# A change to a kernel

A Trainium2 kernel in raw Bass. Each change is traced through the code before it is run; then its result is given, and at the end why.

## The inputs

The reference program's inputs, by name, type and shape:

~~~text
x: float32 [32, 128, 128]
cond_256: float32 [32, 32]
L0_cond_Wq: float32 [128, 128]
L0_cond_Wk: float32 [128, 128]
L0_cond_Wv: float32 [128, 128]
L0_cond_Wo: float32 [128, 128]
L0_cond_g1w: float32 [128, 32]
L0_cond_g1b: float32 [128]
L0_cond_b1w: float32 [128, 32]
L0_cond_b1b: float32 [128]
L0_cond_g2w: float32 [128, 32]
L0_cond_g2b: float32 [128]
L0_cond_b2w: float32 [128, 32]
L0_cond_b2b: float32 [128]
L0_cond_gate_w: float32 [512, 128]
L0_cond_hid_w: float32 [512, 128]
L0_cond_out_w: float32 [128, 512]
~~~

## The kernel

This version passes the check below. Parts that the changes do not touch are left out, as marked.

~~~python
from contextlib import ExitStack
import concourse.bass as bass
from concourse import mybir
ALU = mybir.AluOpType
ACT = mybir.ActivationFunctionType
AX = mybir.AxisListType
F32 = mybir.dt.float32
F32R = mybir.dt.float32r
BF16 = mybir.dt.bfloat16
EPS = 1e-6
def bass_cond_transformer_block(
    nc: bass.Bass,
# ... lines 13 to 20 left out
):
    L, B, D = x.shape
    DT = cond.shape[0]
    H = 16
    DH = D // H
    HC = ffn_out_w.shape[1]
    NB = 4
    G = B // NB
    W = NB * L
    HALVES = 2
    HH = H // HALVES
    HQ = 4
    BEATS = 2 * NB
    BW = HALVES * HQ * L
    WIN = 2
    PB = NB // WIN
    PW = PB * L
    PIECES = WIN * HC
    VW = 32
    VROW = HH * VW + DH
    DEN = HALVES * DH
# ... lines 42 to 48 stand in the diff
    SHIFT = RAW_ROWS
    STK = 16 * 2 * len(Q_PART)
# ... lines 51 to 63 stand in the diff
            return ctx.enter_context(nc.sbuf_tensor(name, shape, dt))
        def bank(name, width=512):
            return ctx.enter_context(nc.psum_tensor(name, [128, width], F32))
        def sem(name):
            return ctx.enter_context(nc.semaphore(name))
# ... lines 69 to 71 left out
        attn_w_s = sb("attn_w_s", [D, 4, D])
        ffn_in_s = sb("ffn_in_s", [D, 2, HC * 128])
        ffn_out_s = sb("ffn_out_s", [128, HC, D])
        qk_hi = sb("qk_hi", [D, 2, D], F32R)
        qk_lo = sb("qk_lo", [D, 2, D], F32R)
        ffn_hi = sb("ffn_hi", [D, 2, HC * 128], F32R)
        ffn_lo = sb("ffn_lo", [D, 2, HC * 128], F32R)
# ... lines 79 to 96 stand in the diff
        ks = [sb(f"ks{u}", [128, HH, W], BF16) for u in range(NBUF)]
        va = [sb(f"va{u}", [L, NB, HALVES * VROW]) for u in range(NBUF)]
        nmax = [sb(f"nmax{u}", [L, 128]) for u in range(2)]
# ... lines 100 to 113 left out
        th = sb("th", [128, 2, PW])
        gated = sb("gated", [128, PW])
        hT = sb("hT", [128, PIECES, PW])
        resid = sb("resid", [L, 2, NB, D])
        score = bank("score", BW)
        raw = bank("raw", BW)
        pv = bank("pv")
        tok = bank("tok")
        ffn = bank("ffn")
        proj = bank("proj")
        s_x = [sem("s_xin0"), sem("s_xin1")]
        s_xrest = sem("s_xrest")
        s_modw, s_modb, s_attnw = sem("s_modw"), sem("s_modb"), sem("s_attnw")
        s_ffnin, s_ffnout = sem("s_ffnin"), sem("s_ffnout")
        s_stack = [sem(f"s_stack{u}") for u in range(NBUF)]
        s_shiftrow = [sem(f"s_shiftrow{u}") for u in range(NBUF)]
# ... lines 130 to 135 stand in the diff
        s_modp, s_mod, s_whi, s_wlo = sem("s_modp"), sem("s_mod"), sem("s_whi"), sem("s_wlo")
        s_sq1 = sem("s_sq1")
        s_ms1, s_inv1, s_xs1, s_xt1, s_xn1, s_hi1, s_lo1 = (sem("s_ms1"), sem("s_inv1"), sem("s_xs1"), sem("s_xt1"),
                                                            sem("s_xn1"), sem("s_hi1"), sem("s_lo1"))
        s_v, s_va = sem("s_v"), sem("s_va")
        s_q, s_qhi, s_qrest, s_qmid, s_qlo = sem("s_q"), sem("s_qhi"), sem("s_qrest"), sem("s_qmid"), sem("s_qlo")
        s_k, s_khi, s_krest, s_kmid, s_klo = sem("s_k"), sem("s_khi"), sem("s_krest"), sem("s_kmid"), sem("s_klo")
        s_raw, s_max, s_maxT, s_shi, s_slo = sem("s_raw"), sem("s_max"), sem("s_maxT"), sem("s_shi"), sem("s_slo")
        s_score, s_exp, s_pv, s_ot, s_tr2, s_rden = (sem("s_score"), sem("s_exp"), sem("s_pv"), sem("s_ot"),
                                                     sem("s_tr2"), sem("s_rden"))
        s_o, s_oTp, s_oT, s_wo, s_x1 = sem("s_o"), sem("s_oTp"), sem("s_oT"), sem("s_wo"), sem("s_x1")
        s_ms2, s_inv2, s_xs2, s_xt2, s_xn2, s_hi2, s_lo2 = (sem("s_ms2"), sem("s_inv2"), sem("s_xs2"), sem("s_xt2"),
                                                            sem("s_xn2"), sem("s_hi2"), sem("s_lo2"))
        s_up, s_tanh, s_gated, s_h, s_y, s_resid, s_fin = (sem("s_up"), sem("s_tanh"), sem("s_gated"), sem("s_h"),
                                                           sem("s_y"), sem("s_resid"), sem("s_fin"))
        def buf(g):
            return g % NBUF
        def stacked(g):
            return STK * (g // NBUF + 1)
        def shifted(g):
            return 32 * (g // NBUF + 1)
        def tile_rows(e, n):
            return slice(HALF_ROWS * e, HALF_ROWS * e + n)
        def batch_cols(t):
# ... lines 160 to 172 stand in the diff
            return bass.ds(g * W + w * PB * D, PB * D)
        block = ctx.enter_context(nc.Block())
        @block.sync
        def _(sp):
            def stack_rows(g, dst, parts, part_of, part, ready):
                sp.wait_ge(ready, g + 1)
# ... lines 179 to 185 stand in the diff
                             shift[:, i, :]).then_inc(s_shiftrow[buf(g)], 16)
            def store(g, w):
                sp.wait_ge(s_fin, WIN * g + w + 1)
                sp.dma_start(out.rearrange("l b d -> l (b d)")[:, window_cols(g, w)],
                             x_s[:, window_cols(g, w)]).then_inc(s_out, 16)
            def stack(g):
                if g >= NBUF:
                    sp.wait_ge(s_score, BEATS * (g - NBUF + 1))
                else:
                    sp.wait_ge(s_zeroq[g], 1)
                    sp.wait_ge(s_zerok[g], 1)
                    sp.wait_ge(s_ones, 1)
                    for i in range(2):
                        sp.dma_start(ks[g][SHIFT + i::HALF_ROWS, :, :].rearrange("p h w -> p (h w)"),
                                     ones[:]).then_inc(s_onerows[g], 16)
                stack_rows(g, ks, kp, K_PART, 0, s_khi)
# ... lines 202 to 208 stand in the diff
            sp.dma_start(mod_b_s[:], mod_b).then_inc(s_modb, 16)
            sp.dma_start(attn_w_s[:], attn_w).then_inc(s_attnw, 16)
            sp.dma_start(x_s[:, W:2 * W], x_cols[:, W:2 * W]).then_inc(s_x[1], 16)
# ... lines 212 to 224 stand in the diff
        def _(pe):
            def split_product(dst, w_hi, w_lo, v_hi, v_lo):
# ... lines 227 to 270 stand in the diff
            def b_maxT(g):
                pe.wait_ge(s_max, BEATS * (g + 1))
                if g == 0:
                    pe.wait_ge(s_nmax0, 2)
                pe.transpose(pv[:, 3 * L:4 * L], nmax[g % 2][:], ident[:]).then_inc(s_maxT, 1)
            def c_score(g, t):
                if t == 0:
                    pe.wait_ge(s_shiftrow[buf(g)], shifted(g))
                    if g < NBUF:
                        pe.wait_ge(s_onerows[g], 32)
                if t % 2 == 0:
                    pe.wait_ge(s_xn1, min(NB * (g + 3) + 2 + t // 2, NB * G))
                if BEATS * g + t > 0:
# ... lines 284 to 291 left out
            def c_pv(g, t, T):
# ... lines 293 to 299 left out
                for e in range(HALVES):
                    for j in range(HQ):
                        at = e * HH * VW + (HQ * (t % 2) + j) * VW
                        mm = pe.matmul(pv[VW * j:VW * j + VW, (t % 2) * L:(t % 2 + 1) * L],
                                       va[buf(g)][:, t // 2, at:at + VW], p_s[:, (BEATS * g + t) % PBUF, pair_cols(e, j)],
                                       start=(e == 0), stop=(e == HALVES - 1))
                mm.then_inc(s_pv, 1)
            def c_tr2(g, i):
# ... lines 308 to 310 left out
                for r in range(2):
                    mm = pe.transpose(tok[:, r * L:(r + 1) * L], ot_s[:, i % 2, r * L:(r + 1) * L], ident[:])
                mm.then_inc(s_tr2, 1)
            def c_tro(g, i):
                pe.wait_ge(s_o, NB * g + i + 1)
                pe.transpose(tok[:, 2 * L:3 * L], o_s[:], ident[:]).then_inc(s_oTp, 1)
            def c_wo(g, i):
                pe.wait_ge(s_oT, NB * g + i + 1)
                pe.matmul(tok[:, 3 * L:4 * L], oT_s[:], attn_w_s[:, 3, :], start=True, stop=True).then_inc(s_wo, 1)
            def d_xt2(g, i, T):
                pe.wait_ge(s_xs2, NB * g + i + 1)
                for f, n in due(T, OT, NB, 2):
                    pe.wait_ge(s_ot, NB * f + n + 1)
                pe.transpose(pv[:, 2 * L:3 * L], xs2[:, i, :], ident[:]).then_inc(s_xt2, 1)
            def d_gate_up(g, p):
                w, ch = divmod(p, HC)
                if g == 0 and p == 0:
# ... lines 328 to 345 stand in the diff
                        pe.wait_ge(s_fin, WIN * g + 1)
                pe.wait_ge(s_h, PIECES * g + HC * w + 2 * half + 2)
                for ch in (2 * half, 2 * half + 1):
                    for b in range(PB):
                        mm = pe.matmul(proj[:, b * D:(b + 1) * D], hT[:, HC * w + ch, b * L:(b + 1) * L],
                                       ffn_out_s[:, ch, :], start=(ch == 0 and b == 0), stop=(ch == HC - 1),
                                       skip_group_check=True)
                mm.then_inc(s_y, 1)
            pe.wait_ge(s_modw, 32)
            for i in range(4):
                mm = pe.matmul(tok[:, i * B:(i + 1) * B], mod_w_s[:, i, :], cond_s[:], start=True, stop=True)
# ... lines 357 to 387 stand in the diff
                for g, i in due(T, TR2, NB, 2):
                    c_tr2(g, i)
        @block.scalar
        def _(act):
            def a_mean(g):
                act.wait_ge(s_xrest, 16)
                act.wait_ge(s_inv1, g)
                for b in range(NB):
                    act.activation(sqx[:, b, :], x_s[:, bass.ds(g * W + b * D, D)], ACT.Square, scale=float(D) ** -0.5,
# ... lines 397 to 406 stand in the diff
                act.wait_ge(s_v, g + 1)
                if g < NBUF:
                    act.wait_ge(s_va0[g], 3)
                else:
                    act.wait_ge(s_pv, BEATS * (g - NBUF + 1))
# ... lines 412 to 425 stand in the diff
                if n >= PBUF:
                    act.wait_ge(s_pv, n - PBUF + 1)
                act.activation(p_s[:, n % PBUF, :], score[:], ACT.Exp, scale=SCALE).then_inc(s_exp, 1)
            def c_ot(g, i):
                act.wait_ge(s_pv, BEATS * g + 2 * i + 2)
                if NB * g + i >= 2:
                    act.wait_ge(s_tr2, NB * g + i - 1)
                act.activation(ot_s[:, i % 2, :], pv[:, 0:2 * L], ACT.Copy).then_inc(s_ot, 1)
            def c_oT(g, i):
# ... lines 435 to 437 left out
                act.activation(oT_s[:], tok[:, 2 * L:3 * L], ACT.Copy).then_inc(s_oT, 1)
            def d_norm(g, i):
# ... lines 440 to 442 left out
                act.activation(xn2[:, i, :], pv[:, 2 * L:3 * L], ACT.Identity,
                               scale=mod[:, 2, bass.ds(g * NB + i, 1)],
                               bias=mod[:, 3, bass.ds(g * NB + i, 1)]).then_inc(s_xn2, 1)
            def d_tanh(g, p):
                n = PIECES * g + p
                if n == 0:
                    act.wait_ge(s_table, 1)
# ... lines 450 to 456 stand in the diff
            act.activation(th[:, 0, 0:NB], mhalf[:], ACT.Exp).then_inc(s_table, 1)
            act.wait_ge(s_modp, 1)
            act.wait_ge(s_modb, 16)
            for i in range(4):
# ... lines 461 to 492 stand in the diff
                dve.wait_ge(s_x[g], 16)
                dve.wait_ge(s_inv1, g)
                for b in range(NB):
                    xb = x_s[:, bass.ds(g * W + b * D, D)]
                    dve.scalar_tensor_tensor(out=sqx[:, b, :], in0=xb, scalar=1.0 / D, in1=xb,
                                             op0=ALU.mult, op1=ALU.mult, accum_out=sq1[:, b:b + 1]).then_inc(s_sq1, 1)
            def a_hi(g, n):
                dve.wait_ge(s_xn1, NB * g + 2 * n + 2)
                if n == 0 and g > 0:
# ... lines 502 to 513 stand in the diff
                    if g == 0:
                        dve.wait_ge(s_nmax0, 2)
                    if g >= 2:
# ... lines 517 to 523 stand in the diff
                if g > 0:
                    dve.wait_ge(s_shiftrow[buf(g - 1)], shifted(g - 1))
                dve.tensor_copy(shift[:, 0, :], pv[0:H * NB, 3 * L:4 * L]).then_inc(s_shi, 1)
                dve.wait_ge(s_shi, g + 1)
                dve.tensor_tensor(shift[:, 1, :], pv[0:H * NB, 3 * L:4 * L], shift[:, 0, :],
                                  ALU.subtract).then_inc(s_slo, 1)
            def c_norm(g, i):
                n = NB * g + i
                dve.wait_ge(s_tr2, n + 1)
                heads = tok[:, 0:2 * L].rearrange("l (q v) -> l q v", v=VW)
                dve.reciprocal(rden[:].rearrange("l (q e) -> l q e", e=HALVES),
                               heads[:, :, DEN:DEN + HALVES]).then_inc(s_rden, 1)
# ... lines 536 to 554 left out
            def d_hi(g, i):
                dve.wait_ge(s_xn2, NB * g + i + 1)
                if g > 0:
                    dve.wait_ge(s_up, PIECES * (g - 1) + HC * (i // PB + 1))
                    dve.wait_ge(s_lo2, NB * (g - 1) + i + 1)
                dve.tensor_copy(xn2_hi[:, i, :], xn2[:, i, :]).then_inc(s_hi2, 1)
            def d_hidden(g, p):
                n = PIECES * g + p
                w, ch = divmod(p, HC)
# ... lines 564 to 575 stand in the diff
                dve.wait_ge(s_resid, WIN * g + w + 1)
# ... lines 577 to 625 stand in the diff
        def _(pool):
            def a_inv(g):
                pool.wait_ge(s_sq1, NB * (g + 1))
                pool.tensor_scalar(ms1[:], sq1[:], EPS, None, ALU.add).then_inc(s_ms1, 1)
                pool.wait_ge(s_ms1, g + 1)
                if g > 0:
                    pool.wait_ge(s_xs1, g)
# ... lines 633 to 654 stand in the diff
                if n > 0:
                    pool.wait_ge(s_xs2, n)
                pool.tensor_tensor(inv2[:, i:i + 1], ms2[:, i:i + 1], mhalf[:, 0:1], ALU.pow).then_inc(s_inv2, 1)
            def d_scale(g, i):
# ... lines 659 to 661 left out
                pool.tensor_tensor(xs2[:, i, :], x1[:, i, :], inv2[:, i:i + 1].to_broadcast([L, D]),
                                   ALU.mult).then_inc(s_xs2, 1)
            def d_lo(g, i):
                pool.wait_ge(s_hi2, NB * g + i + 1)
                if g > 0:
                    pool.wait_ge(s_up, PIECES * (g - 1) + HC * (i // PB + 1))
                pool.tensor_tensor(xn2_lo[:, i, :], xn2[:, i, :], xn2_hi[:, i, :].bitcast(F32),
                                   ALU.subtract).then_inc(s_lo2, 1)
            def d_resid(g, w):
                pool.wait_ge(s_x1, NB * g + PB * (w + 1))
                if g > 1:
                    pool.wait_ge(s_fin, WIN * (g - 2) + w + 1)
                pool.tensor_tensor(resid[:, g % 2, PB * w:PB * (w + 1), :], x1[:, PB * w:PB * (w + 1), :],
                                   x_s[:, window_cols(g, w)].rearrange("l (b d) -> l b d", b=PB),
# ... lines 676 to 687 stand in the diff
            zero_keys(0)
            pool.wait_ge(s_mhalf, 1)
            a_inv(0)
# ... lines 691 to 722 stand in the diff
           L0_cond_b1b, L0_cond_g2w, L0_cond_g2b, L0_cond_b2w, L0_cond_b2b, L0_cond_gate_w, L0_cond_hid_w,
           L0_cond_out_w):
# ... lines 725 to 727 left out
    heads, dim = 16, 128
    x, cond = np.asarray(x), np.asarray(cond_256)
    wq, wk, wv, wo = (np.asarray(w) for w in (L0_cond_Wq, L0_cond_Wk, L0_cond_Wv, L0_cond_Wo))
    def half_dim_head(w):
        return w.reshape(2, heads // 2, dim // heads, dim).transpose(0, 2, 1, 3).reshape(dim, dim)
    def pair_rows(w):
        return w.reshape(2, 2, heads // 4, dim // heads, dim).transpose(1, 2, 0, 3, 4).reshape(dim, dim)
# ... lines 735 to 747 left out
    batch, length, _ = x.shape
# ... lines 749 to 752 left out
~~~

## The check

Each version is built for the chip and then run in the instruction-level simulator with its race detector on. The run must end, and the outputs must be finite and agree with the reference within bounds. A version can fail by a data race, a semaphore race, a deadlock, NaN or inf, wrong values, a read of memory that it has not written, or a refusal by the build. The simulator fills memory that was never written with NaN and refuses most reads of bytes that still belong to an earlier tile.

## Change 1, to the kernel above

~~~diff
--- before.py
+++ after.py
@@ -42,7 +42,7 @@
     PARTS = 3
     Q_PART = [0, 0, 0, 1, 1, 2]
     K_PART = [0, 1, 2, 0, 1, 0]
-    NBUF = 4
+    NBUF = 3
     PBUF = 3
     HALF_ROWS = 64
     RAW_ROWS = 62
@@ -51,13 +51,14 @@
     SCALE = float(DH) ** -0.5
     assert D == 128 and L == 128 and W == 512 and B % (2 * NB) == 0 and H * DH == D and HC == 4
     MEAN, XT1, HI1 = -28, -27, -20
-    VALUE, KEY, QUERY = -19, -19, -18
+    VALUE, KEY, QUERY = -11, -19, -18
     STACK = -17
     RAW, MAXT = -11, -3
     PV = 1
     OT, TR2, NORM, TRO, WO, X1, INV2, XT2, HI2, RESID = 2, 2, 2, 3, 3, 4, 5, 6, 7, 6
     FFN, OUT, FINAL = 10, 15, 17
-    FIRST, LAST = MEAN, BEATS * (G - 1) + FINAL + HC
+    LAST = BEATS * (G - 1) + FINAL + HC
+    SPREAD = BEATS * (G - 1) + MAXT + 1 - FFN
     ctx = ExitStack()
     with ctx:
         def sb(name, shape, dt=F32):
@@ -79,18 +80,19 @@
         mod = sb("mod", [D, 4, B])
         ident = sb("ident", [128, 128])
         mhalf = sb("mhalf", [128, NB])
+        zero = sb("zero", [128, 1])
         ones = sb("ones", [H * NB, L], BF16)
         x_s = sb("x_s", [L, B * D])
         sqx = sb("sqx", [L, NB, D])
         sq1 = sb("sq1", [L, NB])
         ms1 = sb("ms1", [L, NB])
         inv1 = sb("inv1", [L, NB])
-        xs1 = sb("xs1", [L, NB, D])
-        xn1 = sb("xn1", [D, 2, NB, L])
+        xs1 = sb("xs1", [L, 2, NB, D])
+        xn1 = sb("xn1", [D, 3, NB, L])
         xn1_hi = sb("xn1_hi", [D, W], F32R)
         xn1_lo = sb("xn1_lo", [D, W], F32R)
-        qp = sb("qp", [D, PARTS, W], BF16)
-        kp = sb("kp", [D, PARTS, W], BF16)
+        qp = sb("qp", [D, 2, PARTS, W], BF16)
+        kp = sb("kp", [D, 2, PARTS, W], BF16)
         q_rest = sb("q_rest", [D, W])
         k_rest = sb("k_rest", [D, W])
         qs = [sb(f"qs{u}", [128, HH, W], BF16) for u in range(NBUF)]
@@ -130,6 +132,7 @@
         s_out = sem("s_out")
         s_ident0, s_ident, s_mhalf, s_nmax0, s_ones, s_table = (sem("s_ident0"), sem("s_ident"), sem("s_mhalf"),
                                                                 sem("s_nmax0"), sem("s_ones"), sem("s_table"))
+        s_zero = sem("s_zero")
         s_va0 = [sem(f"s_va0{u}") for u in range(NBUF)]
         s_onerows = [sem(f"s_onerows{u}") for u in range(NBUF)]
         s_zeroq, s_zerok = [sem(f"s_zeroq{u}") for u in range(NBUF)], [sem(f"s_zerok{u}") for u in range(NBUF)]
@@ -160,13 +163,25 @@
             return slice((t // 2) * L, (t // 2) * L + L)
         def pair_cols(e, j):
             return slice((e * HQ + j) * L, (e * HQ + j + 1) * L)
-        def due(T, first, n=1, every=1):
+        def due(T, first, n=1, every=1, since=0, floor=0):
             out = []
-            for i in range(n):
-                g, off = divmod(T - first - every * i, BEATS)
-                if off == 0 and 0 <= g < G:
-                    out.append((g, i))
+            for g in range(since, G):
+                for i in range(n):
+                    if T == max(BEATS * g + first + every * i, floor):
+                        out.append((g, i))
             return out
+        def early(g, b):
+            return g == 2 or (g == 3 and b < 2)
+        def xt1_dst(g, b):
+            return tok[:, 0:L] if early(g, b) else score[:, (b % 2) * 512:(b % 2) * 512 + L]
+        def raw_dst(g, t):
+            return score if g == 0 and t % 2 else raw
+        def key_dst(g):
+            return ffn if g == 1 else proj
+        def query_dst(g):
+            return ffn if g == 0 else proj
+        def ffn_dst(n):
+            return ffn[:] if n < SPREAD else (raw[:, 0:512], raw[:, 512:1024], ffn[:])[(n - SPREAD) % 3]
         def scores_in(T):
             return T if 0 <= T < BEATS * G else None
         def window_cols(g, w):
@@ -179,7 +194,7 @@
                 for r in range(len(part_of)):
                     if part_of[r] == part:
                         sp.dma_start(dst[buf(g)][r::DH, :, :].rearrange("p h w -> p (h w)"),
-                                     parts[:, part, :]).then_inc(s_stack[buf(g)], 16)
+                                     parts[:, g % 2, part, :]).then_inc(s_stack[buf(g)], 16)
             def shift_row(g, i, ready):
                 sp.wait_ge(ready, g + 1)
                 sp.dma_start(qs[buf(g)][SHIFT + i::HALF_ROWS, :, :].rearrange("p h w -> p (h w)"),
@@ -202,7 +217,8 @@
                 stack_rows(g, qs, qp, Q_PART, 0, s_qhi)
                 stack_rows(g, ks, kp, K_PART, 1, s_kmid)
                 stack_rows(g, ks, kp, K_PART, 2, s_klo)
-                stack_rows(g, qs, qp, Q_PART, 1, s_qmid)
+                if g > 0:
+                    stack_rows(g, qs, qp, Q_PART, 1, s_qmid)
                 stack_rows(g, qs, qp, Q_PART, 2, s_qlo)
             x_cols = x.rearrange("l b d -> l (b d)")
             sp.dma_start(x_s[:, 0:W], x_cols[:, 0:W]).then_inc(s_x[0], 16)
@@ -212,13 +228,17 @@
             sp.dma_start(ffn_in_s[:], ffn_in_w).then_inc(s_ffnin, 16)
             sp.dma_start(ffn_out_s[:], ffn_out_w).then_inc(s_ffnout, 16)
             sp.dma_start(x_s[:, 2 * W:], x_cols[:, 2 * W:]).then_inc(s_xrest, 16)
-            for T in range(FIRST, LAST + 1):
+            stack(0)
+            stack(1)
+            shift_row(0, 0, s_shi)
+            shift_row(0, 1, s_slo)
+            for T in range(LAST + 1):
                 for g, w in due(T, FINAL, WIN, HC):
                     store(g, w)
-                for g, _ in due(T, MAXT):
+                for g, _ in due(T, MAXT, since=1):
                     shift_row(g, 0, s_shi)
                     shift_row(g, 1, s_slo)
-                for g, _ in due(T, STACK):
+                for g, _ in due(T, STACK, since=2, floor=QUERY + 2 * BEATS + 5):
                     stack(g)
             sp.wait_ge(s_out, 16 * WIN * G)
         @block.tensor
@@ -227,44 +247,59 @@
                 pe.matmul(dst, w_hi, v_hi, start=True, stop=False)
                 pe.matmul(dst, w_hi, v_lo, start=False, stop=False)
                 return pe.matmul(dst, w_lo, v_hi, start=False, stop=True)
-            def a_transpose(g, b, T):
+            def a_transpose(g, b, T=None):
                 pe.wait_ge(s_xs1, g + 1)
-                if scores_in(T) is not None:
-                    pe.wait_ge(s_exp, T + 1)
+                if T is not None:
+                    if scores_in(T) is not None:
+                        pe.wait_ge(s_exp, T + 1)
+                elif early(g, b):
+                    pe.wait_ge(s_xn1, NB * g + b)
                 elif NB * g + b > 1:
                     pe.wait_ge(s_xn1, NB * g + b - 1)
-                at = (b % 2) * 512
-                pe.transpose(score[:, at:at + L], xs1[:, b, :], ident[:]).then_inc(s_xt1, 1)
+                pe.transpose(xt1_dst(g, b), xs1[:, g % 2, b, :], ident[:]).then_inc(s_xt1, 1)
             def a_values(g):
                 pe.wait_ge(s_xn1, NB * (g + 1))
-                if g > NBUF:
-                    pe.wait_ge(s_fin, WIN * (g - NBUF))
-                if g > 0:
-                    pe.wait_ge(s_qrest, g)
+                if g == 0:
+                    pe.wait_ge(s_attnw, 16)
+                    pe.wait_ge(s_krest, 1)
                 else:
-                    pe.wait_ge(s_attnw, 16)
+                    pe.wait_ge(s_qrest, max(g + 1, 3))
+                if g > 3:
+                    pe.wait_ge(s_fin, WIN * (g - 3))
                 for b in range(NB):
-                    mm = pe.matmul(proj[:, b * L:(b + 1) * L], xn1[:, g % 2, b, :], attn_w_s[:, 2, :],
+                    mm = pe.matmul(proj[:, b * L:(b + 1) * L], xn1[:, g % 3, b, :], attn_w_s[:, 2, :],
                                    start=True, stop=True)
                 mm.then_inc(s_v, 1)
             def a_key(g):
-                pe.wait_ge(s_va, g + 1)
                 pe.wait_ge(s_lo1, 2 * (g + 1))
                 if g == 0:
                     pe.wait_ge(s_wlo, 1)
-                split_product(proj[:], qk_hi[:, 1, :], qk_lo[:, 1, :], xn1_hi[:], xn1_lo[:]).then_inc(s_k, 1)
+                elif g == 1:
+                    pe.wait_ge(s_qrest, 1)
+                else:
+                    pe.wait_ge(s_qrest, g)
+                    pe.wait_ge(s_va, g if g > 2 else 1)
+                split_product(key_dst(g)[:], qk_hi[:, 1, :], qk_lo[:, 1, :], xn1_hi[:], xn1_lo[:]).then_inc(s_k, 1)
             def a_query(g):
-                pe.wait_ge(s_krest, g + 1)
-                split_product(proj[:], qk_hi[:, 0, :], qk_lo[:, 0, :], xn1_hi[:], xn1_lo[:]).then_inc(s_q, 1)
+                if g == 1:
+                    pe.wait_ge(s_va, 1)
+                elif g > 1:
+                    pe.wait_ge(s_krest, g + 1)
+                split_product(query_dst(g)[:], qk_hi[:, 0, :], qk_lo[:, 0, :], xn1_hi[:], xn1_lo[:]).then_inc(s_q, 1)
             def b_raw(g, t):
                 if t == 0:
                     pe.wait_ge(s_stack[buf(g)], stacked(g))
-                if BEATS * g + t > 0:
+                if g == 0:
+                    if t == 1:
+                        pe.wait_ge(s_xn1, 2 * NB)
+                    if t >= 2:
+                        pe.wait_ge(s_max, t - 1)
+                else:
                     pe.wait_ge(s_max, BEATS * g + t)
                 for j in range(HQ):
                     for e in range(HALVES):
                         h8 = HQ * (t % 2) + j
-                        mm = pe.matmul(raw[:, pair_cols(e, j)],
+                        mm = pe.matmul(raw_dst(g, t)[:, pair_cols(e, j)],
                                        qs[buf(g)][tile_rows(e, RAW_ROWS), h8, batch_cols(t)],
                                        ks[buf(g)][tile_rows(e, RAW_ROWS), h8, batch_cols(t)], start=True, stop=True)
                 mm.then_inc(s_raw, 1)
@@ -328,18 +363,24 @@
                     pe.wait_ge(s_wlo, 2)
                 if ch == 0:
                     pe.wait_ge(s_lo2, NB * g + PB * (w + 1))
-                if PIECES * g + p > 0:
-                    pe.wait_ge(s_h, PIECES * g + p)
+                n = PIECES * g + p
+                if 0 < n < SPREAD:
+                    pe.wait_ge(s_h, n)
+                elif SPREAD <= n < SPREAD + 2:
+                    pe.wait_ge(s_max, BEATS * G)
+                elif n >= SPREAD + 2:
+                    pe.wait_ge(s_h, n - 2)
                 cs = slice(ch * 128, ch * 128 + 128)
                 hi, lo = (x[:, PB * w:PB * (w + 1), :].rearrange("d b l -> d (b l)") for x in (xn2_hi, xn2_lo))
-                split_product(ffn[:, 0:PW], ffn_hi[:, 0, cs], ffn_lo[:, 0, cs], hi, lo)
-                split_product(ffn[:, PW:2 * PW], ffn_hi[:, 1, cs], ffn_lo[:, 1, cs], hi, lo).then_inc(s_up, 1)
+                split_product(ffn_dst(n)[:, 0:PW], ffn_hi[:, 0, cs], ffn_lo[:, 0, cs], hi, lo)
+                split_product(ffn_dst(n)[:, PW:2 * PW], ffn_hi[:, 1, cs], ffn_lo[:, 1, cs], hi, lo).then_inc(s_up, 1)
             def d_out(g, w, half):
                 if g == 0 and w == 0 and half == 0:
                     pe.wait_ge(s_ffnout, 16)
                 if half == 0:
                     if w == 0:
-                        pe.wait_ge(s_qrest, min(g + NBUF + 1, G))
+                        pe.wait_ge(s_qrest, min(g + 5, G))
+                        pe.wait_ge(s_va, min(g + 4, G))
                         if g > 0:
                             pe.wait_ge(s_fin, WIN * g)
                     else:
@@ -357,31 +398,51 @@
             mm.then_inc(s_modp, 1)
             pe.wait_ge(s_mod, 4)
             pe.wait_ge(s_ident, 1)
-            for T in range(FIRST, LAST + 1):
+            for b in range(NB):
+                a_transpose(0, b)
+            a_key(0)
+            a_query(0)
+            for b in range(NB):
+                a_transpose(1, b)
+            a_values(0)
+            a_key(1)
+            a_query(1)
+            for t in range(BEATS):
+                b_raw(0, t)
+                if t >= HQ:
+                    a_transpose(2, t - HQ)
+            b_maxT(0)
+            for t in range(3):
+                b_raw(1, t)
+                if t < 2:
+                    a_transpose(3, t)
+            for T in range(LAST + 1):
                 for g, t in due(T, 0, BEATS):
                     c_score(g, t)
-                for g, t in due(T, RAW, BEATS):
-                    b_raw(g, t)
+                for g, t in due(T, RAW, BEATS, since=1):
+                    if BEATS * g + RAW + t >= 0:
+                        b_raw(g, t)
                 for g, t in due(T, PV, BEATS):
                     c_pv(g, t, T)
                 for g, p in due(T, FFN, PIECES):
                     d_gate_up(g, p)
                 for g, i in due(T, TRO, NB, 2):
                     c_tro(g, i)
-                for g, _ in due(T, VALUE):
+                for g, _ in due(T, VALUE, since=1, floor=QUERY + 2 * BEATS + 5):
                     a_values(g)
-                for g, _ in due(T, MAXT):
+                for g, _ in due(T, MAXT, since=1):
                     b_maxT(g)
-                for g, b in due(T, XT1, NB, 2):
-                    a_transpose(g, b, T)
+                for g, b in due(T, XT1, NB, 2, since=3):
+                    if not early(g, b):
+                        a_transpose(g, b, T)
                 for w in range(WIN):
                     for g, half in due(T, OUT + HC * w, 2):
                         d_out(g, w, half)
                 for g, i in due(T, WO, NB, 2):
                     c_wo(g, i)
-                for g, _ in due(T, KEY):
+                for g, _ in due(T, KEY, since=2, floor=KEY + 2 * BEATS + 4):
                     a_key(g)
-                for g, _ in due(T, QUERY):
+                for g, _ in due(T, QUERY, since=2, floor=QUERY + 2 * BEATS + 4):
                     a_query(g)
                 for g, i in due(T, XT2, NB, 2):
                     d_xt2(g, i, T)
@@ -397,10 +458,10 @@
                                    accum_out=sq1[:, b:b + 1]).then_inc(s_sq1, 1)
             def a_norm(g, b):
                 act.wait_ge(s_xt1, NB * g + b + 1)
-                if b == 0 and g >= 2:
-                    act.wait_ge(s_v, g - 1)
-                    act.wait_ge(s_lo1, 2 * (g - 1))
-                act.activation(xn1[:, g % 2, b, :], score[:, (b % 2) * 512:(b % 2) * 512 + L], ACT.Identity,
+                if b == 0 and g >= 3:
+                    act.wait_ge(s_v, g - 2)
+                    act.wait_ge(s_lo1, 2 * (g - 2))
+                act.activation(xn1[:, g % 3, b, :], xt1_dst(g, b), ACT.Identity,
                                scale=mod[:, 0, bass.ds(g * NB + b, 1)],
                                bias=mod[:, 1, bass.ds(g * NB + b, 1)]).then_inc(s_xn1, 1)
             def a_values(g):
@@ -412,14 +473,14 @@
                 heads = va[buf(g)][:].rearrange("l b (e q) -> l (b e) q", e=HALVES)[:, :, 0:HH * VW]
                 act.activation(heads.rearrange("l n (h v) -> l n h v", v=VW)[:, :, :, 0:DH],
                                proj[:].rearrange("l (n h d) -> l n h d", h=HH, d=DH), ACT.Copy).then_inc(s_va, 1)
-            def a_high(g, ready, dst, done):
+            def a_high(g, ready, src, dst, done):
                 act.wait_ge(ready, g + 1)
-                if g > 0:
-                    act.wait_ge(s_stack[buf(g - 1)], stacked(g - 1))
-                act.activation(dst[:, 0, :], proj[:], ACT.Copy).then_inc(done, 1)
+                if g > 1:
+                    act.wait_ge(s_stack[buf(g - 2)], stacked(g - 2))
+                act.activation(dst[:, g % 2, 0, :], src[:], ACT.Copy).then_inc(done, 1)
             def a_middle(g, ready, rest, dst, done):
                 act.wait_ge(ready, g + 1)
-                act.activation(dst[:, 1, :], rest[:], ACT.Copy).then_inc(done, 1)
+                act.activation(dst[:, g % 2, 1, :], rest[:], ACT.Copy).then_inc(done, 1)
             def c_exp(g, t):
                 n = BEATS * g + t
                 act.wait_ge(s_score, n + 1)
@@ -450,7 +511,16 @@
                 act.wait_ge(s_up, n + 1)
                 if n >= 2:
                     act.wait_ge(s_gated, n - 1)
-                act.activation(th[:, p % 2, :], ffn[:, 0:PW], ACT.Tanh, scale=0.5).then_inc(s_tanh, 1)
+                act.activation(th[:, p % 2, :], ffn_dst(n)[:, 0:PW], ACT.Tanh, scale=0.5).then_inc(s_tanh, 1)
+            def zero_fill(dst, done):
+                act.activation(dst, zero[:].to_broadcast([128, dst.shape[1]]), ACT.Copy).then_inc(done, 1)
+            def stack_middle_queries():
+                act.wait_ge(s_qmid, 1)
+                act.wait_ge(s_zeroq[0], 1)
+                for r in range(len(Q_PART)):
+                    if Q_PART[r] == 1:
+                        act.dma_start(qs[0][r::DH, :, :].rearrange("p h w -> p (h w)"),
+                                      qp[:, 0, 1, :]).then_inc(s_stack[0], 16)
             act.dma_start(mod_w_s[:], mod_w).then_inc(s_modw, 16)
             act.dma_start(cond_s[:], cond).then_inc(s_modw, 16)
             act.wait_ge(s_mhalf, 1)
@@ -461,32 +531,57 @@
                 act.activation(mod[:, i, :], tok[:, i * B:(i + 1) * B], ACT.Identity,
                                bias=mod_b_s[:, i:i + 1]).then_inc(s_mod, 1)
             act.wait_ge(s_mod, 4)
-            for T in range(FIRST, LAST + 1):
+            for b in range(NB):
+                a_norm(0, b)
+            a_high(0, s_k, key_dst(0), kp, s_khi)
+            a_high(0, s_q, query_dst(0), qp, s_qhi)
+            a_middle(0, s_krest, k_rest, kp, s_kmid)
+            a_middle(0, s_qrest, q_rest, qp, s_qmid)
+            stack_middle_queries()
+            for b in range(NB):
+                a_norm(1, b)
+            a_values(0)
+            a_high(1, s_k, key_dst(1), kp, s_khi)
+            a_high(1, s_q, query_dst(1), qp, s_qhi)
+            a_middle(1, s_krest, k_rest, kp, s_kmid)
+            a_middle(1, s_qrest, q_rest, qp, s_qmid)
+            a_mean(2)
+            act.wait_ge(s_zero, 1)
+            zero_fill(qs[2][:].rearrange("d h w -> d (h w)").bitcast(F32), s_zeroq[2])
+            zero_fill(ks[2][:].rearrange("d h w -> d (h w)").bitcast(F32), s_zerok[2])
+            for b in range(NB):
+                a_norm(2, b)
+            a_mean(3)
+            zero_fill(va[1][:].rearrange("l b v -> l (b v)"), s_va0[1])
+            zero_fill(va[2][:].rearrange("l b v -> l (b v)"), s_va0[2])
+            for b in range(2):
+                a_norm(3, b)
+            for T in range(LAST + 1):
                 for g, t in due(T, 0, BEATS):
                     c_exp(g, t)
                 for g, i in due(T, OT, NB, 2):
                     c_ot(g, i)
-                for g, _ in due(T, MEAN):
-                    if g >= 2:
-                        a_mean(g)
+                for g, _ in due(T, MEAN, since=4):
+                    a_mean(g)
                 for g, p in due(T, FFN, PIECES):
                     d_tanh(g, p)
                 for g, i in due(T, TRO, NB, 2):
                     c_oT(g, i)
                 for g, i in due(T, XT2, NB, 2):
                     d_norm(g, i)
-                for g, _ in due(T, VALUE):
+                for g, _ in due(T, VALUE, since=1, floor=QUERY + 2 * BEATS + 5):
                     a_values(g)
-                for g, b in due(T, XT1, NB, 2):
-                    a_norm(g, b)
-                for g, _ in due(T, QUERY):
-                    a_high(g, s_q, qp, s_qhi)
-                for g, _ in due(T, KEY + 1):
+                for g, b in due(T, XT1, NB, 2, since=3):
+                    if not early(g, b):
+                        a_norm(g, b)
+                for g, _ in due(T, QUERY, since=2, floor=QUERY + 2 * BEATS + 4):
+                    a_high(g, s_q, query_dst(g), qp, s_qhi)
+                for g, _ in due(T, KEY + 1, since=2, floor=KEY + 2 * BEATS + 5):
                     a_middle(g, s_krest, k_rest, kp, s_kmid)
-                for g, _ in due(T, QUERY + 1):
+                for g, _ in due(T, QUERY + 1, since=2, floor=QUERY + 2 * BEATS + 5):
                     a_middle(g, s_qrest, q_rest, qp, s_qmid)
-                for g, _ in due(T, KEY):
-                    a_high(g, s_k, kp, s_khi)
+                for g, _ in due(T, KEY, since=2, floor=KEY + 2 * BEATS + 4):
+                    a_high(g, s_k, key_dst(g), kp, s_khi)
         @block.vector
         def _(dve):
             def a_mean(g):
@@ -502,12 +597,15 @@
                     dve.wait_ge(s_q, g)
                     dve.wait_ge(s_lo1, 2 * g)
                 dve.tensor_copy(xn1_hi[:, 2 * n * L:2 * (n + 1) * L],
-                                xn1[:, g % 2, 2 * n:2 * n + 2, :].rearrange("d b l -> d (b l)")).then_inc(s_hi1, 1)
-            def a_rest(g, parts, rest, high, lowest, done):
+                                xn1[:, g % 3, 2 * n:2 * n + 2, :].rearrange("d b l -> d (b l)")).then_inc(s_hi1, 1)
+            def a_rest(g, src, parts, rest, high, lowest, done):
                 dve.wait_ge(high, g + 1)
                 if g > 0:
                     dve.wait_ge(lowest, g)
-                dve.tensor_tensor(rest[:], proj[:], parts[:, 0, :], ALU.subtract).then_inc(done, 1)
+                dve.tensor_tensor(rest[:], src[:], parts[:, g % 2, 0, :], ALU.subtract).then_inc(done, 1)
+            def lowest_queries():
+                dve.wait_ge(s_qmid, 1)
+                dve.tensor_tensor(qp[:, 0, 2, :], q_rest[:], qp[:, 0, 1, :], ALU.subtract).then_inc(s_qlo, 1)
             def b_max(g, t):
                 dve.wait_ge(s_raw, BEATS * g + t + 1)
                 if t == 0:
@@ -517,7 +615,7 @@
                         dve.wait_ge(s_maxT, g - 1)
                 heads = nmax[g % 2][:, 0:H * NB].rearrange("l (e q j b) -> l e q j b", e=HALVES, q=2, j=HQ)
                 dve.tensor_reduce(heads[:, :, t % 2, :, t // 2],
-                                  raw[:].rearrange("l (e j m) -> l e j m", e=HALVES, j=HQ),
+                                  raw_dst(g, t)[:].rearrange("l (e j m) -> l e j m", e=HALVES, j=HQ),
                                   AX.X, ALU.max, negate=True).then_inc(s_max, 1)
             def b_shift(g):
                 dve.wait_ge(s_maxT, g + 1)
@@ -564,12 +662,12 @@
                 dve.wait_ge(s_tanh, n + 1)
                 if n > 0:
                     dve.wait_ge(s_h, n)
-                dve.scalar_tensor_tensor(out=gated[:], in0=th[:, p % 2, :], scalar=1.0, in1=ffn[:, 0:PW],
+                dve.scalar_tensor_tensor(out=gated[:], in0=th[:, p % 2, :], scalar=1.0, in1=ffn_dst(n)[:, 0:PW],
                                          op0=ALU.add, op1=ALU.mult).then_inc(s_gated, 1)
                 dve.wait_ge(s_gated, n + 1)
                 if g > 0:
                     dve.wait_ge(s_y, 2 * WIN * (g - 1) + 2 * w + ch // 2 + 1)
-                dve.scalar_tensor_tensor(out=hT[:, p, :], in0=gated[:], scalar=0.5, in1=ffn[:, PW:2 * PW],
+                dve.scalar_tensor_tensor(out=hT[:, p, :], in0=gated[:], scalar=0.5, in1=ffn_dst(n)[:, PW:2 * PW],
                                          op0=ALU.mult, op1=ALU.mult).then_inc(s_h, 1)
             def d_final(g, w):
                 dve.wait_ge(s_y, 2 * WIN * g + 2 * w + 2)
@@ -577,49 +675,56 @@
                 dve.tensor_tensor(x_s[:, window_cols(g, w)], proj[:, 0:PB * D],
                                   resid[:, g % 2, PB * w:PB * (w + 1), :].rearrange("l b d -> l (b d)"),
                                   ALU.add).then_inc(s_fin, 1)
-            def zero_stack(u):
+            def zero_queries(u):
                 dve.memset(qs[u][:].bitcast(F32), 0.0).then_inc(s_zeroq[u], 1)
-            def surround_values(u):
-                dve.memset(va[u][:], 0.0).then_inc(s_va0[u], 1)
-                dve.wait_ge(s_va0[u], 1)
-                for e in range(HALVES):
-                    heads = va[u][:, :, e * HH * VW:(e + 1) * HH * VW].rearrange("l b (h v) -> l b h v", v=VW)
-                    dve.memset(heads[:, :, :, DEN + e:DEN + e + 1], 1.0).then_inc(s_va0[u], 1)
             dve.memset(ones[:], 1.0).then_inc(s_ones, 1)
-            zero_stack(0)
+            zero_queries(0)
             a_mean(0)
             dve.wait_ge(s_attnw, 16)
             dve.tensor_copy(qk_hi[:], attn_w_s[:, 0:2, :]).then_inc(s_whi, 1)
-            surround_values(0)
             a_mean(1)
-            for T in range(FIRST, LAST + 1):
+            dve.memset(va[0][:], 0.0).then_inc(s_va0[0], 1)
+            a_hi(0, 0)
+            a_hi(0, 1)
+            zero_queries(1)
+            a_rest(0, key_dst(0), kp, k_rest, s_khi, s_klo, s_krest)
+            a_rest(0, query_dst(0), qp, q_rest, s_qhi, s_qlo, s_qrest)
+            lowest_queries()
+            a_hi(1, 0)
+            a_hi(1, 1)
+            a_rest(1, key_dst(1), kp, k_rest, s_khi, s_klo, s_krest)
+            a_rest(1, query_dst(1), qp, q_rest, s_qhi, s_qlo, s_qrest)
+            for t in range(BEATS):
+                b_max(0, t)
+            b_shift(0)
+            a_hi(2, 0)
+            a_hi(2, 1)
+            for t in range(3):
+                b_max(1, t)
+            for T in range(LAST + 1):
                 for g, w in due(T, FINAL, WIN, HC):
                     d_final(g, w)
                 for g, i in due(T, X1, NB, 2):
                     c_x1(g, i)
                 for g, i in due(T, HI2, NB, 2):
                     d_hi(g, i)
-                for g, _ in due(T, KEY + 1):
-                    a_rest(g, kp, k_rest, s_khi, s_klo, s_krest)
-                for g, _ in due(T, QUERY + 1):
-                    a_rest(g, qp, q_rest, s_qhi, s_qlo, s_qrest)
-                    if g == 0:
-                        zero_stack(1)
-                        surround_values(1)
-                        dve.wait_ge(s_ffnin, 16)
-                        dve.tensor_copy(ffn_hi[:], ffn_in_s[:]).then_inc(s_whi, 1)
-                    if g == 1:
-                        surround_values(2)
-                        surround_values(3)
-                for g, t in due(T, RAW, BEATS):
-                    b_max(g, t)
-                for g, _ in due(T, MAXT):
+                for g, _ in due(T, KEY + 1, since=2, floor=KEY + 2 * BEATS + 5):
+                    a_rest(g, key_dst(g), kp, k_rest, s_khi, s_klo, s_krest)
+                for g, _ in due(T, QUERY + 1, since=2, floor=QUERY + 2 * BEATS + 5):
+                    a_rest(g, query_dst(g), qp, q_rest, s_qhi, s_qlo, s_qrest)
+                for g, t in due(T, RAW, BEATS, since=1):
+                    if BEATS * g + RAW + t >= 0:
+                        b_max(g, t)
+                for g, _ in due(T, MAXT, since=1):
                     b_shift(g)
+                if T == HQ:
+                    dve.wait_ge(s_ffnin, 16)
+                    dve.tensor_copy(ffn_hi[:], ffn_in_s[:]).then_inc(s_whi, 1)
                 for g, p in due(T, FFN, PIECES):
                     d_hidden(g, p)
                 for g, i in due(T, NORM, NB, 2):
                     c_norm(g, i)
-                for g, _ in due(T, HI1):
+                for g, _ in due(T, HI1, since=3):
                     a_hi(g, 0)
                     a_hi(g, 1)
         @block.gpsimd
@@ -633,22 +738,23 @@
                 pool.tensor_tensor(inv1[:], ms1[:], mhalf[:], ALU.pow).then_inc(s_inv1, 1)
             def a_scale(g):
                 pool.wait_ge(s_inv1, g + 1)
-                if g > 0:
-                    pool.wait_ge(s_xt1, NB * g)
-                pool.tensor_tensor(xs1[:], x_s[:, bass.ds(g * W, W)].rearrange("l (b d) -> l b d", b=NB),
+                if g > 1:
+                    pool.wait_ge(s_xt1, NB * (g - 1))
+                pool.tensor_tensor(xs1[:, g % 2], x_s[:, bass.ds(g * W, W)].rearrange("l (b d) -> l b d", b=NB),
                                    inv1[:].unsqueeze(2).to_broadcast([L, NB, D]), ALU.mult).then_inc(s_xs1, 1)
             def a_lo(g, n):
                 pool.wait_ge(s_hi1, 2 * g + n + 1)
                 if n == 0 and g > 0:
                     pool.wait_ge(s_q, g)
                 at = slice(2 * n * L, 2 * (n + 1) * L)
-                pool.tensor_tensor(xn1_lo[:, at], xn1[:, g % 2, 2 * n:2 * n + 2, :].rearrange("d b l -> d (b l)"),
+                pool.tensor_tensor(xn1_lo[:, at], xn1[:, g % 3, 2 * n:2 * n + 2, :].rearrange("d b l -> d (b l)"),
                                    xn1_hi[:, at].bitcast(F32), ALU.subtract).then_inc(s_lo1, 1)
             def a_lowest(g, rest, parts, mid, done):
                 pool.wait_ge(mid, g + 1)
-                if g > 0:
-                    pool.wait_ge(s_stack[buf(g - 1)], stacked(g - 1))
-                pool.tensor_tensor(parts[:, 2, :], rest[:], parts[:, 1, :], ALU.subtract).then_inc(done, 1)
+                if g > 1:
+                    pool.wait_ge(s_stack[buf(g - 2)], stacked(g - 2))
+                pool.tensor_tensor(parts[:, g % 2, 2, :], rest[:], parts[:, g % 2, 1, :],
+                                   ALU.subtract).then_inc(done, 1)
             def d_inv(g, i):
                 n = NB * g + i
                 pool.wait_ge(s_ms2, n + 1)
@@ -676,12 +782,16 @@
                                    ALU.add).then_inc(s_resid, 1)
             def zero_keys(u):
                 pool.memset(ks[u][:].bitcast(F32), 0.0).then_inc(s_zerok[u], 1)
-            def zero_queries(u):
-                pool.memset(qs[u][:].bitcast(F32), 0.0).then_inc(s_zeroq[u], 1)
+            def surround_values(u):
+                pool.wait_ge(s_va0[u], 1)
+                for e in range(HALVES):
+                    heads = va[u][:, :, e * HH * VW:(e + 1) * HH * VW].rearrange("l b (h v) -> l b h v", v=VW)
+                    pool.memset(heads[:, :, :, DEN + e:DEN + e + 1], 1.0).then_inc(s_va0[u], 1)
             pool.memset(mhalf[:], -0.5).then_inc(s_mhalf, 1)
             pool.memset(ident[:], 0.0).then_inc(s_ident0, 1)
             pool.memset(nmax[0][:], 0.0).then_inc(s_nmax0, 1)
             pool.memset(nmax[1][:], 0.0).then_inc(s_nmax0, 1)
+            pool.memset(zero[:], 0.0).then_inc(s_zero, 1)
             pool.wait_ge(s_ident0, 1)
             pool.affine_select(out=ident[:], in_=ident[:], compare_op=ALU.not_equal, fill=1.0, base=0,
                                pattern=[[-1, 128]], channel_multiplier=1).then_inc(s_ident, 1)
@@ -691,32 +801,44 @@
             a_scale(0)
             pool.wait_ge(s_whi, 1)
             pool.tensor_tensor(qk_lo[:], attn_w_s[:, 0:2, :], qk_hi[:].bitcast(F32), ALU.subtract).then_inc(s_wlo, 1)
-            for T in range(FIRST, LAST + 1):
+            a_lo(0, 0)
+            a_lo(0, 1)
+            a_inv(1)
+            a_scale(1)
+            zero_keys(1)
+            a_lowest(0, k_rest, kp, s_kmid, s_klo)
+            surround_values(0)
+            a_lo(1, 0)
+            a_lo(1, 1)
+            a_lowest(1, k_rest, kp, s_kmid, s_klo)
+            a_lowest(1, q_rest, qp, s_qmid, s_qlo)
+            a_inv(2)
+            a_scale(2)
+            a_inv(3)
+            a_scale(3)
+            a_lo(2, 0)
+            a_lo(2, 1)
+            surround_values(1)
+            surround_values(2)
+            for T in range(LAST + 1):
                 for g, i in due(T, INV2, NB, 2):
                     d_inv(g, i)
                     d_scale(g, i)
-                for g, _ in due(T, MEAN):
-                    if g > 0:
-                        a_inv(g)
-                        a_scale(g)
-                for g, _ in due(T, KEY + 1):
+                for g, _ in due(T, MEAN, since=4):
+                    a_inv(g)
+                    a_scale(g)
+                for g, _ in due(T, KEY + 1, since=2, floor=KEY + 2 * BEATS + 5):
                     a_lowest(g, k_rest, kp, s_kmid, s_klo)
-                for g, _ in due(T, QUERY + 1):
+                for g, _ in due(T, QUERY + 1, since=2, floor=QUERY + 2 * BEATS + 5):
                     a_lowest(g, q_rest, qp, s_qmid, s_qlo)
-                    if g == 0:
-                        zero_keys(1)
-                        pool.wait_ge(s_whi, 2)
-                        pool.tensor_tensor(ffn_lo[:], ffn_in_s[:], ffn_hi[:].bitcast(F32),
-                                           ALU.subtract).then_inc(s_wlo, 1)
-                        zero_keys(2)
-                        zero_queries(2)
-                        zero_keys(3)
-                        zero_queries(3)
+                if T == HQ + 1:
+                    pool.wait_ge(s_whi, 2)
+                    pool.tensor_tensor(ffn_lo[:], ffn_in_s[:], ffn_hi[:].bitcast(F32), ALU.subtract).then_inc(s_wlo, 1)
                 for g, w in due(T, RESID, WIN, HC):
                     d_resid(g, w)
                 for g, i in due(T, HI2, NB, 2):
                     d_lo(g, i)
-                for g, _ in due(T, HI1):
+                for g, _ in due(T, HI1, since=3):
                     a_lo(g, 0)
                     a_lo(g, 1)
 def kernel(x, cond_256, L0_cond_Wq, L0_cond_Wk, L0_cond_Wv, L0_cond_Wo, L0_cond_g1w, L0_cond_g1b, L0_cond_b1w,
~~~

### Trace

1. The hunks in diff order.
 - Constants: `NBUF` 4 to 3, `VALUE` -19 to -11, `FIRST` replaced by `SPREAD`.
 - SBUF: `zero` is new, `xs1` has 2 slots, `xn1` 3, `qp`/`kp` 2. New semaphore `s_zero`.
 - Helpers: `due` gains `since`/`floor`; `early`, `xt1_dst`, `raw_dst`, `key_dst`, `query_dst`, `ffn_dst` pick PSUM targets in `tok`, `score`, `raw`, `ffn`, `proj`.
 - SP: prologue `stack(0)`, `stack(1)`, shift rows of group 0. Group 0's middle queries move to ACT.
 - PE: new waits in transposes, values, key, query, raw, gate_up and out; explicit prologue; loop from T=0.
 - ACT: prologue, `zero_fill`, ACT-issued DMAs.
 - DVE: prologue, `lowest_queries`, `ffn_hi` copy at T=4.
 - Pool: `surround_values`, prologue, `ffn_lo` at T=5.

2. Space. `NBUF` 3 frees one `qs` and one `ks` (8192 B each) and one `va` (4·528·4 = 8448 B). Growth is `xs1` 2048, `xn1` 2048, `qp`+`kp` 6144 and 4 for `zero`. The net is smaller. PSUM stays at 2+2+1+1+1+1 = 8 banks.

3. Does `due` drop or repeat work at T=0? RAW with `since=1` gives T=-3+t for group 1. With floor 0, t=0..3 all match T=0, but `BEATS * g + RAW + t >= 0` keeps only t=3. The prologue did t=0..2. XT1 of group 3 falls at -3, -1, 1, 3; b=0,1 fold to T=0 and `not early` skips them on PE and ACT alike. Group 2 has KEY at T=1, QUERY 2, rests at 2 and 3, STACK 3. VALUE of groups 1, 2, 3 falls at T=3, 5, 13. Nothing is lost.

4. `proj`/`ffn` in the prologue. Key 0 goes to `proj`, query 0 to `ffn`. `a_values(0)` overwrites `proj` after `pe.wait_ge(s_krest, 1)`, and that DVE read itself follows ACT's through `s_khi`. Key 1 overwrites `ffn` after `s_qrest` 1; query 1 overwrites `proj` after `s_va` 1. Key 2 waits `s_qrest` 2, query 2 waits `s_krest` 3, and values 1 waits `max(2,3)=3`. These close.

5. Values 2 (T=5) follows values 1 (T=3) in `proj` with no key between them. Its waits are `s_xn1` 12 and `s_qrest` 3. Neither names `s_va` 2, so does PE overwrite what ACT is copying? On PE, `c_score(0,4)` at T=4 already waited `s_xn1` for 4·3+2+2 = 16. The sixteenth increment is `a_norm(3,3)`, at T=3. ACT's T=3 order puts VALUE before XT1, so `a_values(1)` precedes that norm. The Trainium skill states that ScalarE's queue is strict FIFO, though it also says neighbouring ACTIVATEs overlap a little. The copy's reads are nevertheless ahead of the norm's completion in that ordered stream. The order is indirect but present. Key 3 then waits `s_va` 3 explicitly.

6. Steady `proj`. Key g+1 waits `s_va` g+1 and `s_qrest` g+1. `d_out(g,0,0)` at 8g+15 waits `s_qrest` g+5 and `s_va` g+4, matching query g+4 at 8g+14 and values g+3 at 8g+13. Values g+4 at 8g+21 waits `s_fin` 2(g+1), which `d_final(g,1)` in the same beat supplies. For the last groups `min(...,G)` caps both. This closes without a cycle.

7. `score` and `tok`. Raw (0,1) writes `score` after `s_xn1` 8, so all eight norms have read it. Later t waits `s_max` t-1, which frees the buffer used by t-2. `c_score(0,0)` waits `s_shiftrow[0]` 32, behind `b_shift(0)`, `s_maxT` and `s_max` 8. Early transposes use one `tok` region, each after `s_xn1` equal to its own index. `c_score(0,0)` also waits `s_xn1` 14, so all six early reads precede any `c_tr2`. Transpose (3,2) at T=1 waits `s_exp` 2; score t=2 waits `s_xn1` 15.

8. Ring slots.
 - `xs1`: `a_scale(2)` waits `s_xt1` 4, `a_scale(3)` waits 8.
 - `xn1`: norm 3 waits `s_v` 1 and `s_lo1` 2; norm 4 waits 2 and 4. Values 1 at T=3 precedes norm 4 at T=5.
 - `kp`/`qp`: group 2 waits `s_stack[0]` at 192; group 5 waits `s_stack[0]` at 384.
 - `qs`/`ks`: `stack(3)` at T=7 waits `s_score` 8, reached in T=7 itself. The group 1 shift rows were issued at T=5, ahead of it.
 - `va`: ACT's values 3 at T=13 waits `s_pv` 8, while PV 7 of group 0 is at T=8.

9. Semaphores with two producers. `s_stack[0]` gets 10 DMAs from SP and 2 from ACT, 192 in all, and every wait takes the full total. Group 3 cannot add before group 0's scores, which follow that total. `s_qlo` is raised by DVE for group 0 and by Pool for group 1. Pool's waits `s_qmid` 2, whose chain passes `a_rest(1)`, which waits `s_qlo` 1, so neither can stand in for the other. `s_va0[u]` goes 1, then Pool's two after waiting for that one.

10. Initialisation. `zero` is written by Pool and read after `act.wait_ge(s_zero, 1)`. The fills cover 2048 fp32 words of `qs[2]` and `ks[2]` and 2112 of `va[1]`, `va[2]`, all SBUF fp32, legal on ACT. `va[0]` is cleared by DVE. `stack_middle_queries` waits `s_qmid` 1 and `s_zeroq[0]` 1 before its DMAs. `stack(2)` waits both zero flags.

11. Prologue deadlock? PE's raw (0,0) needs `stack(0)`, fed by khi, kmid, klo, qhi, qmid, qlo of group 0; all sit before any dependence on raw. `a_transpose(2,0)` needs `s_xs1` 3, from Pool after ACT's `a_mean(2)`, which needs only `s_inv1` 2. `a_mean(3)` follows the norms of group 2, fed by PE between raw beats that wait only on DVE's maxima. DVE's `a_hi(2,1)` waits `s_xn1` 12, already fed. `b_maxT(0)` precedes raw (1,0), so `b_shift(0)` does not hold DVE. ACT's `a_values(0)` needs Pool's `surround_values(0)`, behind `s_kmid` 1, raised earlier on ACT. No cycle.

12. First loop beats. At T=2 ACT's query high waits PE's query 2, which waits `s_krest` 3 from DVE, which needs `s_khi` 3 from T=1. At T=3 values 1 waits `s_qrest` 3, issued by DVE in T=3. `ffn_hi` at T=4 and `ffn_lo` at T=5 precede the first gate at T=10.

13. `SPREAD`. Piece n runs at T=n+10, so n=`SPREAD` is T=8(G-1)-2, two beats after the last raw. It and the next wait `s_max` 8G, then take `raw` banks 0 and 1. `SPREAD`+2 takes `ffn` after `s_h` = `SPREAD`, meaning piece `SPREAD`-1 is done. `SPREAD`+3 reuses `raw` bank 0 after `s_h` = `SPREAD`+1. `th` and `gated` keep their waits. ACT on piece n+1 and DVE on n are in different banks.

14. Some lines of `c_score`, `c_pv` and `c_tr2` are left out and untouched, and their relative beats are unchanged. No fault was found. The riskiest access is PE's `a_values(2)` write to `proj` over the values of group 1, closed by `pe.wait_ge(s_xn1, min(NB * (g + 3) + 2 + t // 2, NB * G))` at t=4 together with ACT's queue order. The forecast is a pass.

Verdict before the run: it passes the check (chance of passing: 82 in 100).

### Result

The version failed with a data race.

~~~text
PsumBankConflict: PSUM bank conflict (core 0): PE WRITE(pv) and the earlier Activation READ(pv) both use PSUM bank 4, partitions 0-31, and nothing orders them: the earlier instruction is Activation instruction #325 and engine PE is only synchronized with Activation instructions through #323.
Prior Instruction I-4230 : ACT Activation wait:S[s_lo2]>=27 out=[dt.float32@xn2_set+256:[[512, 128], [1, 128]]] in=[dt.float32@pv_set+256:[[512, 128], [1, 128]], dt.float32@mod_set+126:[[128, 128], [1, 1]], dt.float32@mod_set+94:[[128, 128], [1, 1]], 0] func=ActivationFunctionType.Identity  update:S[s_xn2]++1
Current Instruction I-3301 :  PE Matmult wait:S[s_xs2]>=32 out=[dt.float32@pv_set+256:[[512, 128], [1, 128]]] in=[dt.float32@ident_set:[[128, 128], [1, 128]], dt.float32@xs2_set+384:[[512, 128], [1, 128]]] start_tensor_calc=True stop_tensor_calc=True is_transpose=True tile_size=(128, 128) tile_position=(0, 0)  update:S[s_xt2]++1
~~~

## Trying a fix

PE's access is `d_xt2(7, 3)`: `s_xs2` 32, `xs2` offset 384. Activation's #325 is `d_norm(7, 2)`: `mod` offsets 94 and 126 are column 30. Both use `pv[:, 2 * L:3 * L]`, at T=68 and T=66. `d_xt2` waits only for `s_ot` of its own beat, and OT ends at T=64. Formerly piece 58 at T=68 waited `s_h` 58, hence piece 57's tanh at T=67, behind that norm. With `SPREAD` = 44, `pe.wait_ge(s_h, n - 2)` asks 56, hence only the tanh of T=65. `c_wo(7, 3)` adds just `oT` of T=65, which fits #323. The transpose needs the previous norm's `s_xn2`. A wait there names the actual reader and keeps the spread pieces. The transposes at T=62, 64 and 66 are covered by `s_ot` or `s_oT`.

~~~diff
--- before.py
+++ after.py
@@ -355,4 +355,5 @@
             def d_xt2(g, i, T):
                 pe.wait_ge(s_xs2, NB * g + i + 1)
+                pe.wait_ge(s_xn2, NB * g + i)
                 for f, n in due(T, OT, NB, 2):
                     pe.wait_ge(s_ot, NB * f + n + 1)
~~~

Transpose number n now follows norm n-1, the last reader of its columns, for every group. That norm stands two beats earlier on ACT and needs only earlier PE work, so no cycle is added; for the first transpose the count is 0. Activation raises `s_xn2` in queue order, so later increments are ordered after the counted ones. The remaining risk is another order in the last beats that also leaned on `s_h`; the printed waits on `proj`, `th` and `hT` are explicit. Chance of passing: 85 in 100.

The patched version passed the check.

The run confirms the missing edge: with the `s_xn2` wait the check passes (the patched version was not run on a chip). It cures the fault. The try's "needs only earlier PE work" is too narrow: the message shows that `d_norm(7, 2)` also waits for Pool's `s_lo2` 27, and part of `d_norm` is left out, so that no deadlock follows rests on the run. The wait also stands at earlier transposes, where `s_ot` or `s_oT` already gives that order, so there it is redundant. Only an overlap that the shared bank forbids is given up; all of the change stays. Restoring `s_h` n for the late pieces would close the gap too, at the cost of the loosened gate.

## Why change 1 failed

The rule is the check's: a PE write and an ACT read of one PSUM bank on the same partitions must be ordered. Before the change the FFN wait `pe.wait_ge(s_h, PIECES * g + p)` gave that order through ACT's queue, without naming `pv`. The Trainium skill's PSUM page says that such an overlap on a chip raises `PSUM_COLLISION` and can return wrong data, so a chip is exposed whenever the timing coincides.

The trace in hindsight. Step 13 went wrong by what it left out. It checked the buffers of the loosened wait by name: "`th` and `gated` keep their waits. ACT on piece n+1 and DVE on n are in different banks." It treated the `s_h` wait as guarding only the FFN buffers and did not ask what else PE learned from it.

`d_xt2` is printed with waits on `s_xs2` and `s_ot` alone. Running its `due(T, OT, NB, 2)` for g = 7 gives n = 2 at T = 62, n = 3 at T = 64, and nothing at 66 and 68. Other routes fail as well. At T = 66 piece 56 waits `s_lo2` 30, which covers only `d_norm(7, 1)`. At T = 68 piece 58 has ch = 2, so it has no `s_lo2` wait. `s_xs2` does not help, because Pool issues `d_scale(7, 3)` before `d_lo(7, 2)` in T = 67. Part of `d_scale` is left out, but the message gives PE no order past #323.

Step 14's claim that no fault was found and its choice of riskiest access fall with this. No step follows the reuse of the bank `pv`. Step 11 has a harmless slip: `a_mean(2)` needs not only `s_inv1` 2 but also `s_xrest` 16, raised by a load that SP issues before `stack(0)`. The arithmetic of step 13 for `SPREAD` and of step 3 for the beats of groups 2 and 3 holds.

To carry over. When a per-beat wait is loosened to let a pipeline run ahead, list every buffer and bank whose reuse relied on that wait, directly or through another engine's queue order, and run the last group by hand, where the next group's waits no longer exist.
